# A change to a kernel

A Trainium2 kernel in raw Bass. Each change is traced through the code before it is run; then its result is given, and at the end why.

## The inputs

From the reference program:

~~~python
kernel_name = 'mk_macaron_d1_jaxref_r2_974712'
_drawn_inputs = setup_inputs
def setup_inputs(seed: int=0):
    np.random.seed(seed)
    _w = jnp.asarray
    def _L0_attn_setup():
        import jax, jax.numpy as jnp
        import numpy as np
        B, S, DIM, H = (2, 1024, 512, 16)
        D = DIM // H
        def _xavier(key, shape):
            a = float(np.sqrt(6.0 / (shape[0] + shape[1])))
            return jax.random.uniform(key, shape, minval=-a, maxval=a, dtype=jnp.float32)
        def _split_heads(t):
            b, s, _ = t.shape
            return t.reshape(b, s, H, D).transpose(0, 2, 1, 3).reshape(b * H, s, D)
        key = jax.random.key(seed)
        ks = jax.random.split(key, 8)
        x = jax.random.normal(ks[0], (B, S, DIM), dtype=jnp.float32)
        Wq = _xavier(ks[1], (DIM, DIM))
        Wk = _xavier(ks[2], (DIM, DIM))
        Wv = _xavier(ks[3], (DIM, DIM))
        Wo = _xavier(ks[4], (DIM, DIM))
        bq = jax.random.normal(ks[5], (DIM,), dtype=jnp.float32) * 0.02
        bk = jax.random.normal(ks[6], (DIM,), dtype=jnp.float32) * 0.02
        bv = jax.random.normal(ks[7], (DIM,), dtype=jnp.float32) * 0.02
        bo = jnp.zeros((DIM,), dtype=jnp.float32)
        return {'x': x, 'Wq': Wq, 'bq': bq, 'Wk': Wk, 'bk': bk, 'Wv': Wv, 'bv': bv, 'Wo': Wo, 'bo': bo}
    _L0_attn_in = _L0_attn_setup()
    def _L0_ffn_setup():
        import jax, jax.numpy as jnp
        import numpy as np
        B, S, D, E, H, K = (64, 1024, 512, 32, 2048, 8)
        key = jax.random.key(seed)
        k0, k1, k2, k3 = jax.random.split(key, 4)
        x = jax.random.normal(k0, (B, S, D), jnp.float32)
        gate_w = jax.random.normal(k1, (E, D), jnp.float32) * (1.0 / np.sqrt(D))
        gate_b = jnp.zeros((E,), jnp.float32)
        w1 = jax.random.normal(k2, (E, D + 1, H), jnp.float32) * (1.0 / np.sqrt(D + 1))
        w2 = jax.random.normal(k3, (E, H + 1, D), jnp.float32) * (1.0 / np.sqrt(H + 1))
        return {'x': x, 'gate_w': gate_w, 'gate_b': gate_b, 'w1': w1, 'w2': w2}
    _L0_ffn_in = _L0_ffn_setup()
    _d = {'L0_attn_x': _L0_attn_in['x'], 'L0_attn_Wq': _L0_attn_in['Wq'], 'L0_attn_bq': _L0_attn_in['bq'], 'L0_attn_Wk': _L0_attn_in['Wk'], 'L0_attn_bk': _L0_attn_in['bk'], 'L0_attn_Wv': _L0_attn_in['Wv'], 'L0_attn_bv': _L0_attn_in['bv'], 'L0_attn_Wo': _L0_attn_in['Wo'], 'L0_attn_bo': _L0_attn_in['bo'], 'L0_ffn_gate_w': _L0_ffn_in['gate_w'], 'L0_ffn_gate_b': _L0_ffn_in['gate_b'], 'L0_ffn_w1': _L0_ffn_in['w1'], 'L0_ffn_w2': _L0_ffn_in['w2']}
    _x0 = _d['L0_attn_x']
    _d['L0_attn_x'] = jax.random.normal(jax.random.fold_in(jax.random.key(seed), 1), (8, 1024, 512), dtype=_x0.dtype)
    del _x0
    return _d
def setup_inputs(seed=0):
    import zlib
    import numpy as np
    out = dict(_drawn_inputs(seed))
    spreads = {'L0_attn_bo': (0.0, 0.1), 'L0_ffn_gate_b': (0.0, 2.0)}
    factors = {'L0_attn_bq': 64.0, 'L0_attn_bk': 64.0, 'L0_attn_bv': 2.881}
    for name, (base, spread) in spreads.items():
        noise = np.random.default_rng([zlib.crc32(name.encode()), seed]).standard_normal(out[name].shape)
        drawn = base * np.exp(spread * noise) if base else spread * noise
        out[name] = jnp.asarray(drawn.astype(out[name].dtype))
    for name, factor in factors.items():
        out[name] = (out[name] * factor).astype(out[name].dtype)
    return out
~~~

## The kernel

This version passes the check below. Parts that the changes do not touch are left out, as marked.

~~~python
import concourse.bass as bass
from concourse import mybir
from contextlib import ExitStack
class Engine:
    def __init__(self, eng):
        self.eng, self.met = eng, {}
    def wait_ge(self, sem, value):
        if value > self.met.get(id(sem), 0):
            self.eng.wait_ge(sem, value)
            self.met[id(sem)] = value
    def dma_start(self, out, in_):
        return self.eng.dma_start(out, in_)
def macaron_block(nc, x, Wq, bq, Wk, bk, Wv, bv, Wo, bo, gate_w, gate_b, w1, w2, out):
    F = mybir.dt.float32
# ... lines 15 to 18 left out
    B, S, D, E, H = 8, 1024, 512, 32, 2048
    NT = B * S // 128
    LOWEST = -3.4028234663852886e38
# ... lines 22 to 32 stand in the diff
        SIZE = 57040
        CUT = 38272
        big = ctx.enter_context(nc.sbuf_tensor("big", [128, CUT], F))
        big2 = ctx.enter_context(nc.sbuf_tensor("big2", [128, SIZE - CUT], F))
        base = nc.sbuf_base - 4 * SIZE
        ps = ctx.enter_context(nc.psum_tensor("ps", [128, 8, 512], F))
        def sem(name):
            return ctx.enter_context(nc.semaphore(name))
# ... lines 41 to 47 left out
        SLOT = 4096
        w_at = 4 * SLOT
        xg_at = w_at + 3 * SLOT
        a = Area(xg_at + SLOT)
        m_at = a.at
        M = [a.take(2048).rearrange("p (h t) -> p h t", h=2) for _ in range(2)]
# ... lines 54 to 56 left out
        O = a.take(1024).rearrange("p (g n) -> p g n", g=2)
# ... lines 58 to 60 left out
        tri_at = a.at
# ... lines 62 to 68 stand in the diff
        os_at = a.at
        OS = [a.take(512) for _ in range(8)]
        hid_at = a.at
# ... lines 72 to 75 left out
        xs_at = a.at
        a.take(2048)
        oc_at = a.at
        a.take(2048)
        MT = a.take(256).rearrange("p (c e) -> p c e", c=8)
        assert a.at <= SIZE
        def at(p, n):
            t = Area(p)
            return t.take(n)
# ... lines 85 to 94 left out
        KH, KL, ATH, ATL = (halves(f"s{i}", wo_at + 512 * i, 512) for i in range(4))
# ... lines 96 to 104 left out
        X1 = [s.take(512) for _ in range(4)]
        PB = [s.take(1536).rearrange("p (u n) -> p u n", u=3) for _ in range(2)]
        X2, AT = s.take(512), s.take(512)
# ... lines 108 to 111 left out
        L = [at(xs_at, 1024), s.take(1024)]
        assert s.at == 4 * SLOT
        n3 = Area(hid_at)
        NX = 13
        XN3 = [n3.take(512) for _ in range(NX)]
# ... lines 117 to 125 left out
        XT4 = [at(p, 2048).rearrange("p (k t) -> p k t", k=4) for p in (wo_at, hid_at, ht_at)]
# ... lines 127 to 135 stand in the diff
        RS = [SM[:, 52 + i:53 + i] for i in range(4)]
        NHALF = SM[:, 56:57]
        GB = SM[:, 57:58]
        HALF = SM[:, 58:59]
        T8 = SM[:, 64:72]
        NMX = SM[:, 72:73]
        SUM = SM[:, 73:74]
        NM = [SM[:, 76 + i:77 + i] for i in range(2)]
        RSUM = SM[:, 74:75]
        DEN = SM[:, 80:96]
        RDEN = SM[:, 96:112]
        MVG = [SM[:, 112 + 8 * i:120 + 8 * i].rearrange("p (t m) -> p t m", m=2) for i in range(2)]
# ... lines 148 to 196 stand in the diff
            before[g] = max((h for h in range(g) if slot_of(h) == slot_of(g)), default=None)
# ... lines 198 to 216 left out
        def mm(o, l, r, start, stop):
            return nc.tensor.matmul(o, l, r, start=start, stop=stop, skip_group_check=True)
# ... lines 219 to 222 left out
        def tt(o, p, q, op):
            return nc.vector.tensor_tensor(o, p, q, op)
# ... lines 225 to 237 left out
        def select_pool(pool):
            pool.wait_ge(s_ht0, 4)
            nc.gpsimd.memset(SEL, 0.0).then_inc(s_selc, 1)
            for q in range(4):
                for v in range(4):
                    pool.wait_ge(s_selc, 1 + 4 * q + v)
                    nc.gpsimd.affine_select(out=SEL[:, 0:284], in_=SEL[:, 0:284], compare_op=ALU.not_equal, fill=1.0,
                                            base=28 + v - 1024 * q - 256 * v, pattern=[[-1, 284]],
                                            channel_multiplier=32).then_inc(s_selc, 1)
        def hidden_pool(pool, p):
# ... lines 248 to 251 left out
            else:
                pool.wait_ge(s_mtok, 16)
            for v in range(4):
# ... lines 255 to 261 stand in the diff
            act.wait_ge(s_cst, 7)
            nc.scalar.copy(UPTO, TRI).then_inc(s_tri, 1)
            nc.scalar.activation(AFTER, TRI, ACT.Identity, scale=-1.0, bias=1.0).then_inc(s_tri, 1)
        def topk_max(dve, e):
            R_ = quad(e % 8)
            if e < 8:
# ... lines 268 to 287 stand in the diff
            W = M[m][R_, b // 4, :]
            dve.wait_ge(s_exp, e + 1)
            nc.vector.reciprocal(RSUM[R_, :], SUM[R_, :]).then_inc(s_rsum, 1)
# ... lines 291 to 293 left out
        def merge_transpose_pe(pe, e, k):
# ... lines 295 to 297 left out
            for c in range(8):
                t = nc.tensor.transpose(ps[:, k, 32 * c:32 * c + 32],
                                        M[m][q:q + 32, b // 4, 128 * c:128 * c + 128], IDN[q:q + 32, q:q + 32])
            t.then_inc(s_mtr, 1)
# ... lines 302 to 309 stand in the diff
            pe.wait_ge(s_mt, e + 1)
# ... lines 311 to 325 left out
        def merge_end_dve(dve, e, k):
# ... lines 327 to 329 left out
            nc.vector.tensor_reduce(
                MG[:, :, 0:256].rearrange("p k (e b) -> p k e b", b=8)[:, :, :, e % 8],
                ps[:, k, :].rearrange("p (k q e) -> p k e q", k=4, q=4), AX.X, ALU.add).then_inc(s_mg, 1)
# ... lines 333 to 339 stand in the diff
                load_x(g)
# ... lines 341 to 390 left out
        def gate_act(act):
            act.wait_ge(s_gwT, 1)
            nc.scalar.copy(GT, ps[:, 0, 0:128].rearrange("p (k e) -> p k e", k=4)).then_inc(s_gt, 1)
            for g in range(-2, NG + 5):
                for j in range(4):
# ... lines 396 to 402 left out
                    if 0 <= g + 1 < NG:
                        h = g + 1
                        act.wait_ge(s_nm4, h + 1)
                        nc.scalar.activation(XLA[h % NX4][:, j, :], XLA[h % NX4][:, j, :], ACT.Identity,
                                             bias=NMG[h % 2][:, j:j + 1],
                                             scale=RSG[h % 2][:, j:j + 1]).then_inc(s_norm, 1)
                if 0 <= g - 1 < NG:
                    h = g - 1
# ... lines 411 to 417 stand in the diff
                for b in batch(g, 4):
# ... lines 419 to 469 left out
        def load_chunk(sp, g):
            e, part = (g // 4) % E, g % 4
            slot = slot_of(g)
            if part < 2:
                src = w1[e, 0:512, :].rearrange("(p k) n -> p k n", k=4)[:, 2 * part:2 * part + 2, :]
                dst = ring[slot].rearrange("p (k n) -> p k n", k=2)
            else:
                src = w2[e, 0:2048, :].rearrange("(j c i) n -> c j (i n)", j=4, i=4)[:, 2 * part - 4:2 * part - 2, :]
                dst = ring[slot].rearrange("p (j n) -> p j n", j=2)
            if before[g] is not None:
                sp.wait_ge(s_used, before[g] + 1)
            sp.dma_start(dst, src).then_inc(d_ring[slot], 16)
# ... lines 482 to 501 left out
        def load_xg(sp, h):
            sp.wait_ge(s_mtok, 4)
# ... lines 504 to 512 stand in the diff
                load_weight(sp, 1)
                load_xg(sp, 0)
                load_xg(sp, 1)
                load_weight(sp, 2)
# ... lines 517 to 527 stand in the diff
            for e in range(E):
                x, g = E * p + e, 4 * (E * p + e)
# ... lines 530 to 558 left out
                for j in range(4):
# ... lines 560 to 565 left out
                    if j % 2 == 1:
# ... lines 567 to 574 stand in the diff
            if p == 0:
# ... lines 576 to 604 left out
        def experts_dve(dve, p):
            dve.wait_ge(s_ht0, 4 * p + 4)
            for e in range(E):
# ... lines 608 to 615 left out
                if p == 0 and e == 0:
                    weights_dve(dve)
# ... lines 618 to 629 stand in the diff
            dve.wait_ge(d_b2, 64 * p + 64)
            for h in range(2):
                tt(O[:, h, :], ps[:, 6 + h, :], B2, ALU.add).then_inc(s_o, 1)
        def weights_pe(pe):
            for m in range(4):
                pe.wait_ge(d_wst[m % 2], 16 * (m // 2 + 1))
                for kt in range(4):
# ... lines 637 to 639 left out
                    for o in range(4):
                        t = nc.tensor.transpose(ps[:, 2 + u % 2, 128 * o:128 * o + 128],
# ... lines 642 to 648 stand in the diff
        def weights_act(act):
# ... lines 650 to 704 left out
        def ahead_dve(dve, t):
# ... lines 706 to 710 left out
            nc.vector.tensor_scalar(PST[t % 2][:, 2, :], ps[:, 2 + q % 2, :], STD[:, t:t + 1], None,
                                    ALU.mult).then_inc(s_ped, 1)
# ... lines 713 to 724 stand in the diff
                dve.wait_ge(s_och, h + 1)
                tt(OCL[h], ps[:, 4 + h, :].rearrange("p (k t) -> p k t", k=4), OCH[h].bitcast(F),
# ... lines 727 to 733 stand in the diff
            for h in range(2):
                act.wait_ge(s_ocT, h + 1)
                nc.scalar.copy(OCH[h], ps[:, 4 + h, :].rearrange("p (k t) -> p k t", k=4)).then_inc(s_och, 1)
# ... lines 737 to 758 left out
        def attention_sp(sp):
# ... lines 760 to 781 left out
            for n in range(-2, NT + 2):
                if 4 <= n + 3 < NT:
                    sp.wait_ge(s_x2, n)
# ... lines 785 to 794 stand in the diff
                m = n + 2
                if 0 <= m < NT and m % 8 == 7 and m // 8 + 2 < B:
                    sp.wait_ge(s_c, m + 1)
                    load_m(m // 8 + 2)
                if n == 1:
                    sp.wait_ge(s_ow, 6)
                    for g in range(4 * E, 4 * E + 3):
                        load_chunk(sp, g)
# ... lines 803 to 825 stand in the diff
                outer_pe(pe, v)
            pe.wait_ge(s_tri, 2)
            pe.wait_ge(s_wol, 1)
            for n in range(-2, NT + 9):
                live = 0 <= n < NT
                nxt = 0 <= n + 1 < NT
# ... lines 832 to 845 left out
                if live and c < 7:
# ... lines 847 to 852 left out
                    for g in range(4):
                        for r in range(4):
                            at_ = 128 * g + 32 * r
                            t = mm(ps[32 * r:32 * r + 32, 3, 32 * g:32 * g + 32], PB[i][:, 1, at_:at_ + 32],
                                   PB[i][:, 2, at_:at_ + 32], True, True)
                    t.then_inc(s_kv, 1)
# ... lines 859 to 865 stand in the diff
                            R_ = slice(32 * r, 32 * r + 32)
                            t = mm(ps[:, 4 + r, 128 * g:128 * g + 128], h4(KT)[R_, g, :], h4(QT)[R_, g, :], True, True)
# ... lines 868 to 885 left out
                if 0 <= n - 2 < NT:
# ... lines 887 to 889 left out
                    pe.wait_ge(s_L3, logged(n - 2))
                    transpose4(1, XN3[(n - 2) % NX]).then_inc(s_g3T, 1)
                m = n + 2
                if m < NT:
                    if live:
                        pe.wait_ge(s_st, 4 * n + 4)
                    b = m // 8
                    pe.wait_ge(d_ms[b % 2], 64 * (b // 2 + 1))
                    pe.wait_ge(d_os[b // 4], 16 * 16)
                    for u in range(4):
                        t = mm(ps[:, 4 + u, :], MS[b % 2][32 * u:32 * u + 32, 128 * (m % 8):128 * (m % 8) + 128],
# ... lines 901 to 940 left out
        def attention_act(act):
            center_act(act)
            act.wait_ge(s_xsl, NT)
# ... lines 944 to 954 stand in the diff
                    nc.scalar.copy(KT, ps[:, 0, :]).then_inc(s_kt, 1)
                    act.wait_ge(s_qtT, n + 1)
# ... lines 957 to 978 stand in the diff
                    nc.scalar.copy(XT3[(n - 2) % 4], ps[:, 1, :].rearrange("p (k t) -> p k t", k=4)).then_inc(s_xt3, 1)
                if live:
                    act.wait_ge(s_av, n + 1)
                    act.wait_ge(s_atl, n)
                    nc.scalar.copy(AT, ps[:, 3, :]).then_inc(s_at, 1)
# ... lines 984 to 996 stand in the diff
                    act.wait_ge(s_lg3, m // 4 + 1)
                    act.wait_ge(s_wt, 8 + m // 8 - 3)
# ... lines 999 to 1006 left out
        def attention_dve(dve):
# ... lines 1008 to 1021 stand in the diff
                c = n % 8
                gb, done = divmod(n - 10, 8)
                m = n + 1
                if nxt:
# ... lines 1026 to 1036 stand in the diff
                    if c:
                        dve.wait_ge(s_kva, kvs(n))
# ... lines 1039 to 1049 stand in the diff
                        dve.wait_ge(s_S, 4 * n + r + 1)
                        tt(h4(ST[:, r, :]), h4(ps[:, 4 + r, :]), TRI.unsqueeze(1).broadcast_to([128, 4, 128]),
                           ALU.mult).then_inc(s_st, 1)
                if 0 <= n - 1 < NT:
                    m = n - 1
                    dve.wait_ge(s_op, m + 1)
# ... lines 1056 to 1082 stand in the diff
                    topk_mask(dve, 8 + gb)
                if n >= 10 and done == 1:
                    topk_weights(dve, 8 + gb)
                if n >= 10 and done == 4:
# ... lines 1087 to 1196 stand in the diff
            sp = Engine(eng)
            gate_sp(sp)
# ... lines 1199 to 1204 stand in the diff
            consts_pool(pool)
            gate_pool(pool)
            keybias_pool(pool)
            hidden_pool(pool, 0)
# ... lines 1209 to 1217 stand in the diff
            consts_act(act)
# ... lines 1219 to 1255 left out
~~~

## The check

Each version is built for the chip and then run in the instruction-level simulator with its race detector on. The run must end, and the outputs must be finite and agree with the reference within bounds. A version can fail by a data race, a semaphore race, a deadlock, NaN or inf, wrong values, a read of memory that it has not written, or a refusal by the build. The simulator fills memory that was never written with NaN and refuses most reads of bytes that still belong to an earlier tile.

## Change 1, to the kernel above

~~~diff
--- before.py
+++ after.py
@@ -22,11 +22,9 @@
     EPS = 1e-5
     xtd = nc.dram_tensor("xt_scratch", (B * S // 512, 128, 4, 512), F).ap()
     pd = nc.dram_tensor("p_scratch", (NT, 128, 3, D), F).ap()
-    XW = D + E
-    xmd = nc.dram_tensor("x2_weight_scratch", (B * S, XW), F).ap()
+    x2d = nc.dram_tensor("x2_scratch", (B, S, D), F).ap()
     xs = x.rearrange("b (c p) d -> (b c) p d", p=128)
-    x2s = xmd.rearrange("(n p) d -> n p d", p=128)
-    outr = out.rearrange("b s d -> (b s) d")
+    x2s = x2d.rearrange("b (c p) d -> (b c) p d", p=128)
     outs = out.rearrange("b (c p) d -> (b c) p d", p=128)
     ctx = ExitStack()
     with ctx:
@@ -62,7 +60,6 @@
         a.take(256)
         GT = a.take(128).rearrange("p (k e) -> p k e", k=4)
         BK, BO = a.take(512), a.take(512)
-        sm_at = a.at
         SM = a.take(384)
         wo_at = a.at
         WO = a.take(2048).rearrange("p (k n) -> p k n", k=4)
@@ -127,9 +124,9 @@
         XLA = [at(p, 2048).rearrange("p (t d) -> p t d", t=4) for p in (*range(w_at, m_at, 2048), os_at, os_at + 2048)]
         NX4 = len(XLA)
         TILES = [[XLA[n // 4][:, n % 4, :] for n in range(4 * NX4)], XN3]
-        XS = [at(wo_at + XW * i, XW) for i in range(11)] + [at(xs_at + XW * i, XW) for i in range(5)]
-        PICK, RANK = M[0][:, 0, :], M[0][:, 1, :]
-        WT = [BK[:, 32 * i:32 * i + 32] for i in range(16)]
+        FX = [at(p, 2048).rearrange("p (r n) -> p r n", r=4)
+              for p in (*range(0, w_at, 2048), os_at, os_at + 2048, wo_at, m_at, xs_at, oc_at, w_at, w_at + 2048)]
+        assert len(FX) == NT // 4
         ST6 = [SM[:, 8 * i:8 * i + 6] for i in range(4)]
         MV = [SM[:, 32 + 4 * i:34 + 4 * i] for i in range(4)]
         VE = [SM[:, 48 + i:49 + i] for i in range(4)]
@@ -148,49 +145,48 @@
         VEG, RSG, NMG = ([SM[:, p + 4 * i:p + 4 + 4 * i] for i in range(2)] for p in (128, 136, 144))
         STD = SM[:, 160:224]
         BVT = SM[:, 224:228]
-        ROW0 = [SM[:, 232 + h:233 + h] for h in range(2)]
-        NONE = SM[:, 240:248]
-        EARLIER = SM[:, 256:384]
-        IDX = nc.alloc_sbuf_tensor_at("idx", [128, 16], mybir.dt.uint32, offset=base + 4 * (sm_at + 160))[:, :]
+        SX2 = [SM[:, 228 + i:229 + i] for i in range(2)]
+        SQ2 = [SM[:, 230 + i:231 + i] for i in range(2)]
+        SX1 = [SM[:, 6 + 8 * i:7 + 8 * i] for i in range(2)]
+        SQ1 = [SM[:, 22 + 8 * i:23 + 8 * i] for i in range(2)]
         NG = NT // 4
         def sem(name):
             return ctx.enter_context(nc.semaphore(name))
         def sems(name, n):
             return [sem(f"{name}{i}") for i in range(n)]
-        d_gw, d_bias, d_b1, d_b2 = (sem(n) for n in ("d_gw", "d_bias", "d_b1", "d_b2"))
+        d_gw, d_gb, d_bias, d_b1, d_b2 = (sem(n) for n in ("d_gw", "d_gb", "d_bias", "d_b1", "d_b2"))
         d_xg, d_ring, d_wst = sems("d_xg", NX4), sems("d_ring", 8), sems("d_wst", 2)
         d_xts, d_xgl, d_pst = sems("d_xts", 3), sems("d_xgl", 2), sems("d_pst", 2)
         d_os, d_ms, d_pb = sems("d_os", 2), sems("d_ms", 2), sems("d_pb", 4)
         d_x1, d_x2 = sems("d_x1", 4), sems("d_x2", 2)
-        d_mt, d_pick, d_fs = sem("d_mt"), sems("d_pick", 2), sem("d_fs")
-        s_rank, s_cnt, s_own, s_twt = (sem(n) for n in ("s_rank", "s_cnt", "s_own", "s_twt"))
+        d_fl, d_fs = sems("d_fl", 3), sem("d_fs")
         s_cst, s_selc, s_tri, s_gwT, s_gt, s_bk, s_ht0 = (sem(n) for n in (
             "s_cst", "s_selc", "s_tri", "s_gwT", "s_gt", "s_bk", "s_ht0"))
         s_bst4, s_bag4, s_ve4, s_std, s_rs4, s_nm4, s_norm, s_tp4, s_xt4a, s_xt4d, s_lg4, s_L4 = (sem(n) for n in (
             "s_bst4", "s_bag4", "s_ve4", "s_std", "s_rs4", "s_nm4", "s_norm", "s_tp4", "s_xt4a", "s_xt4d", "s_lg4",
             "s_L4"))
-        s_top, s_exp, s_rsum, s_wt, s_mtr, s_mt, s_mtok, s_pr3, s_mend, s_mg = (
-            sem(n) for n in ("s_top", "s_exp", "s_rsum", "s_wt", "s_mtr", "s_mt", "s_mtok",
+        s_max, s_rep, s_nmx, s_ne, s_exp, s_rsum, s_wt, s_mtr, s_mt, s_mtok, s_pr3, s_mend, s_mg = (
+            sem(n) for n in ("s_max", "s_rep", "s_nmx", "s_ne", "s_exp", "s_rsum", "s_wt", "s_mtr", "s_mt", "s_mtok",
                              "s_pr3", "s_mend", "s_mg"))
         s_used, s_hg, s_htT, s_ht, s_pt, s_sel, s_o = (sem(n) for n in (
             "s_used", "s_hg", "s_htT", "s_ht", "s_pt", "s_sel", "s_o"))
         s_wT, s_wth, s_wtl, s_bo, s_bo2, s_xsh, s_xsl, s_pu, s_pea, s_ped = (sem(n) for n in (
             "s_wT", "s_wth", "s_wtl", "s_bo", "s_bo2", "s_xsh", "s_xsl", "s_pu", "s_pea", "s_ped"))
-        s_oc, s_ocT, s_och, s_ocl, s_ow, s_os = (sem(n) for n in (
-            "s_oc", "s_ocT", "s_och", "s_ocl", "s_ow", "s_os"))
-        s_c, s_x1, s_tk, s_tq, s_tv, s_x1st, s_x1ag, s_x1ve, s_x1rs, s_x1b = (sem(n) for n in (
-            "s_c", "s_x1", "s_tk", "s_tq", "s_tv", "s_x1st", "s_x1ag", "s_x1ve", "s_x1rs", "s_x1b"))
-        s_kb, s_qe, s_ke, s_v, s_ktT, s_kt, s_qtT, s_qt, s_S, s_st, s_av, s_at = (sem(n) for n in (
-            "s_kb", "s_qe", "s_ke", "s_v", "s_ktT", "s_kt", "s_qtT", "s_qt", "s_S", "s_st", "s_av", "s_at"))
+        s_ost, s_oag, s_oc, s_ocT, s_och, s_ocl, s_ow, s_os = (sem(n) for n in (
+            "s_ost", "s_oag", "s_oc", "s_ocT", "s_och", "s_ocl", "s_ow", "s_os"))
+        s_c, s_x1, s_tk, s_tq, s_tv, s_x1sq, s_x1ve, s_x1rs, s_x1b = (sem(n) for n in (
+            "s_c", "s_x1", "s_tk", "s_tq", "s_tv", "s_x1sq", "s_x1ve", "s_x1rs", "s_x1b"))
+        s_eb, s_qb, s_qe, s_ke, s_v, s_ktT, s_kt, s_qtT, s_qt, s_S, s_st, s_av, s_at = (sem(n) for n in (
+            "s_eb", "s_qb", "s_qe", "s_ke", "s_v", "s_ktT", "s_kt", "s_qtT", "s_qt", "s_S", "s_st", "s_av", "s_at"))
         s_kh, s_kl, s_after, s_ath, s_atl, s_woh, s_wol = (sem(n) for n in (
             "s_kh", "s_kl", "s_after", "s_ath", "s_atl", "s_woh", "s_wol"))
         s_upto, s_pr, s_red, s_rcp, s_qn, s_kv, s_kva, s_nm = (sem(n) for n in (
             "s_upto", "s_pr", "s_red", "s_rcp", "s_qn", "s_kv", "s_kva", "s_nm"))
-        s_op, s_x2, s_x2st, s_x2ag, s_x2ve, s_x2rs, s_x2n, s_g3T, s_xt3, s_lg3, s_L3, s_fin, s_fout = (
-            sem(n) for n in ("s_op", "s_x2", "s_x2st", "s_x2ag", "s_x2ve", "s_x2rs", "s_x2n", "s_g3T", "s_xt3", "s_lg3",
+        s_op, s_x2, s_x2sq, s_x2ve, s_x2rs, s_x2n, s_g3T, s_xt3, s_lg3, s_L3, s_fin, s_fout = (
+            sem(n) for n in ("s_op", "s_x2", "s_x2sq", "s_x2ve", "s_x2rs", "s_x2n", "s_g3T", "s_xt3", "s_lg3",
                              "s_L3", "s_fin", "s_fout"))
         def slot_of(g):
-            return g % 4 if g < 4 * E else (4, 5, 6, 7, 2, 0, 1, 3)[g % 8]
+            return g % 4 if g < 4 * E else 4 + g % 4
         turn, turns = {}, [0] * 8
         before = {}
         for g in range(8 * E):
@@ -255,7 +251,7 @@
                 pool.wait_ge(s_ht0, 4 * p + v)
                 nc.gpsimd.memset(HT[v], 0.0).then_inc(s_ht0, 1)
         def keybias_pool(pool):
-            pool.wait_ge(d_bias, 16 * 11)
+            pool.wait_ge(d_bias, 16 * 7)
             pool.wait_ge(s_rs4, NG)
             nc.gpsimd.tensor_tensor(BK, BK, BQ, ALU.add).then_inc(s_bk, 1)
         def consts_act(act):
@@ -268,20 +264,21 @@
                 dve.wait_ge(s_L4, 2 * e + 2)
             else:
                 dve.wait_ge(s_L3, 8 * (e - 8) + 8)
-            nc.vector.max(T8[R_, :], L[e // 8][R_, :]).then_inc(s_top, 1)
+            nc.vector.max(T8[R_, :], L[e // 8][R_, :]).then_inc(s_max, 1)
         def topk_replace(dve, e):
             R_, b, m = quad(e % 8), e % 8, e // 8
-            dve.wait_ge(s_top, 4 * e + 1)
-            nc.vector.match_replace(M[m][R_, b // 4, :], T8[R_, :], L[e // 8][R_, :], LOWEST).then_inc(s_top, 1)
-            nc.vector.tensor_scalar(NMX[R_, :], T8[R_, 0:1], -1.0, None, ALU.mult).then_inc(s_top, 1)
+            dve.wait_ge(s_max, e + 1)
+            nc.vector.match_replace(M[m][R_, b // 4, :], T8[R_, :], L[e // 8][R_, :], LOWEST).then_inc(s_rep, 1)
+            nc.vector.tensor_scalar(NMX[R_, :], T8[R_, 0:1], -1.0, None, ALU.mult).then_inc(s_nmx, 1)
         def topk_mask(dve, e):
             R_, b, m = quad(e % 8), e % 8, e // 8
             W = M[m][R_, b // 4, :]
-            dve.wait_ge(s_top, 4 * e + 2)
-            tt(W, L[e // 8][R_, :], W, ALU.not_equal).then_inc(s_top, 1)
+            dve.wait_ge(s_rep, e + 1)
+            tt(W, L[e // 8][R_, :], W, ALU.not_equal).then_inc(s_ne, 1)
         def topk_exp(act, e):
             R_ = quad(e % 8)
-            act.wait_ge(s_top, 4 * e + 4)
+            act.wait_ge(s_nmx, e + 1)
+            act.wait_ge(s_ne, e + 1)
             nc.scalar.activation(L[e // 8][R_, :], L[e // 8][R_, :], ACT.Exp, bias=NMX[R_, :], accum_out=SUM[R_, :]).then_inc(s_exp, 1)
         def topk_weights(dve, e):
             R_, b, m = quad(e % 8), e % 8, e // 8
@@ -302,8 +299,6 @@
         def merge_transpose_act(act, e, k):
             act.wait_ge(s_mtr, e + 1)
             act.wait_ge(s_mtok, e)
-            if e > 8:
-                act.wait_ge(d_mt, 16 * (e - 8))
             nc.scalar.copy(MT, ps[:, k, 0:256].rearrange("p (c e) -> p c e", c=8)).then_inc(s_mt, 1)
         def merge_tokens_pe(pe, e, k):
             b, m = e % 8, e // 8
@@ -333,7 +328,7 @@
         def gate_sp(sp):
             sp.dma_start(GW, gate_w).then_inc(d_gw, 16)
             for r in range(4):
-                sp.dma_start(GB[32 * r:32 * r + 32, :], gate_b.rearrange("(e a) -> e a", a=1)).then_inc(d_bias, 16)
+                sp.dma_start(GB[32 * r:32 * r + 32, :], gate_b.rearrange("(e a) -> e a", a=1)).then_inc(d_gb, 16)
             def load_x(g):
                 sp.dma_start(XLA[g % NX4], xs[4 * g:4 * g + 4].rearrange("t p d -> p t d")).then_inc(d_xg[g % NX4], 16)
             for g in range(NX4):
@@ -411,7 +406,7 @@
                     b, i = h // 2, h % 2
                     q = 32 * (b % 4)
                     act.wait_ge(s_lg4, h + 1)
-                    act.wait_ge(d_bias, 16 * 11)
+                    act.wait_ge(d_gb, 64)
                     act.wait_ge(s_wt, b - 3)
                     nc.scalar.activation(L[0][q:q + 32, 512 * i:512 * i + 512], ps[q:q + 32, 4, :], ACT.Identity,
                                          bias=GB[q:q + 32, :]).then_inc(s_L4, 1)
@@ -504,9 +499,10 @@
             sp.wait_ge(s_xsl, 4 * h - 4)
             sp.wait_ge(d_xts[h % 3], 16 * (h // 3 + 1))
             sp.dma_start(XG[h % 2], xtd[h]).then_inc(d_xgl[h % 2], 16)
-        def store_mt(sp, b):
-            sp.wait_ge(s_mt, 8 + b + 1)
-            sp.dma_start(xmd[S * b:S * b + S, D:XW].rearrange("(c p) e -> p c e", p=128), MT).then_inc(d_mt, 16)
+        def load_fx(sp, i):
+            h, c = i // 8, i % 8
+            src = x2s[32 * h:32 * h + 32].rearrange("(r c) p d -> c p r d", r=4)[c]
+            sp.dma_start(FX[i], src).then_inc(d_fl[(i >= 8) + (i >= 14)], 16)
         def experts_sp(sp, p):
             if p == 0:
                 load_weight(sp, 0)
@@ -517,11 +513,16 @@
                 load_weight(sp, 3)
             for e in range(E):
                 for g in range(4 * E * p + 4 * e, 4 * E * p + 4 * e + 4):
-                    ahead = 8 if p else 4
-                    if (g + ahead) // (4 * E) == p:
-                        load_chunk(sp, g + ahead)
+                    if (g + 4) // (4 * E) == p:
+                        load_chunk(sp, g + 4)
                 if p == 0 and e % 2 == 1 and 2 <= e // 2 + 1 < NT // 4:
                     load_xg(sp, e // 2 + 1)
+                if p == 1 and 8 <= e < 20 and e % 2 == 0:
+                    load_fx(sp, 8 + (e - 8) // 2)
+            if p == 1:
+                for i in (14, 15):
+                    sp.wait_ge(s_used, 8 * E - 3)
+                    load_fx(sp, i)
         def experts_pe(pe, p):
             pe.wait_ge(d_b1, 64 * p + 64)
             pe.wait_ge(s_mg, 8 * p + 8)
@@ -567,8 +568,6 @@
                         t.then_inc(s_used, 1)
                 if p == 0 and e == 0:
                     weights_pe(pe)
-                if p == 1 and 1 <= e < 3:
-                    rank_pe(pe, e - 1)
             if p == 0:
                 ahead_pe(pe, NT - 2)
             scatter_pe(pe, p, 7)
@@ -618,12 +617,6 @@
                     split_dve(dve, 0)
                 if p == 0 and e:
                     ahead_dve(dve, 2 * e - 1)
-                if p == 1 and 1 <= e < 3:
-                    rank_dve(dve, e - 1)
-                if p == 1 and e < 2:
-                    pick_dve(dve, e)
-                if p == 1 and e >= 16:
-                    weight_dve(dve, e - 16)
             if p == 0:
                 ahead_dve(dve, NT - 2)
             dve.wait_ge(s_sel, 8 * p + 8)
@@ -642,7 +635,7 @@
                                                 WST[m % 2][:, o, 128 * kt:128 * kt + 128], IDN[:, :])
                     t.then_inc(s_wT, 1)
             pe.wait_ge(s_wth, 16)
-            pe.wait_ge(d_bias, 16 * 11)
+            pe.wait_ge(d_bias, 16 * 7)
             for g in range(4):
                 t = mm(ps[:, 2, :], BVT[:, g:g + 1].broadcast_to([128, 128]), WO[:, g, :], g == 0, g == 3)
             t.then_inc(s_bo, 1)
@@ -713,12 +706,12 @@
         def center_dve(dve):
             for h in range(2):
                 dve.wait_ge(s_o, h + 1)
-                nc.vector.bn_stats(ST6[h], O[:, h, :]).then_inc(s_oc, 1)
+                nc.vector.bn_stats(ST6[h], O[:, h, :]).then_inc(s_ost, 1)
             for h in range(2):
-                dve.wait_ge(s_oc, h + 1)
-                nc.vector.bn_aggr(MV[h], ST6[h]).then_inc(s_oc, 1)
+                dve.wait_ge(s_ost, h + 1)
+                nc.vector.bn_aggr(MV[h], ST6[h]).then_inc(s_oag, 1)
             for h in range(2):
-                dve.wait_ge(s_oc, h + 3)
+                dve.wait_ge(s_oag, h + 1)
                 nc.vector.tensor_scalar(OC[h], O[:, h, :], MV[h][:, 0:1], 0.5, ALU.subtract, ALU.mult).then_inc(s_oc, 1)
             ahead_dve(dve, NT - 1)
             for h in range(2):
@@ -727,7 +720,7 @@
                    ALU.subtract).then_inc(s_ocl, 1)
         def center_pe(pe):
             for h in range(2):
-                pe.wait_ge(s_oc, h + 5)
+                pe.wait_ge(s_oc, h + 1)
                 pe.wait_ge(s_pt, 8)
                 transpose4(4 + h, OC[h]).then_inc(s_ocT, 1)
         def center_act(act):
@@ -785,10 +778,7 @@
                     load_x1(n + 3)
                 if 0 <= n - 1 < NT:
                     sp.wait_ge(s_x2, n)
-                    sp.dma_start(x2s[n - 1][:, 0:D], X2).then_inc(d_x2[(n - 1) % 2], 16)
-                    sp.dma_start(outs[n - 1], X2).then_inc(d_x2[(n - 1) % 2], 16)
-                if n >= 13 and (n - 13) % 8 == 0 and n < NT:
-                    store_mt(sp, (n - 13) // 8)
+                    sp.dma_start(x2s[n - 1], X2).then_inc(d_x2[(n - 1) % 2], 16)
                 if 0 <= n and n + 4 < NT:
                     sp.wait_ge(s_av, n + 1)
                     load_p(n + 4)
@@ -803,23 +793,23 @@
                 if n == NT:
                     sp.wait_ge(s_pr, NT)
                     load_b1(sp)
-            sp.wait_ge(s_av, NT)
-            sp.wait_ge(s_op, NT)
-            load_chunk(sp, 4 * E + 3)
-            load_chunk(sp, 4 * E + 4)
-            sp.wait_ge(s_x2, NT)
-            load_chunk(sp, 4 * E + 5)
-            sp.wait_ge(s_x2n, NT)
-            sp.wait_ge(d_x2[0], 32 * (NT // 2))
-            sp.wait_ge(d_x2[1], 32 * (NT // 2))
-            load_chunk(sp, 4 * E + 6)
-            sp.wait_ge(s_lg3, NT // 4)
-            sp.wait_ge(s_wt, 16)
-            load_chunk(sp, 4 * E + 7)
-            store_mt(sp, 7)
+                    sp.wait_ge(s_av, NT)
+                    sp.wait_ge(d_x2[0], 16 * 16)
+                    sp.wait_ge(d_x2[1], 16 * 16)
+                    load_fx(sp, 0)
+                    load_fx(sp, 4)
+                if n == NT + 1:
+                    sp.wait_ge(s_op, NT)
+                    load_chunk(sp, 4 * E + 3)
+                    sp.wait_ge(s_x2n, NT)
+                    sp.wait_ge(d_x2[1], 16 * (NT // 2))
+                    for i in (1, 2, 3, 5, 6):
+                        load_fx(sp, i)
             sp.wait_ge(s_mg, 16)
             load_b2(sp)
-            sp.wait_ge(d_mt, 16 * B)
+            load_fx(sp, 7)
+            sp.wait_ge(d_x2[0], 16 * (NT // 2))
+            sp.wait_ge(d_x2[1], 16 * (NT // 2))
         def attention_pe(pe):
             center_pe(pe)
             for v in range(5):
@@ -859,7 +849,7 @@
                 if live:
                     pe.wait_ge(s_kt, n + 1)
                     pe.wait_ge(s_qt, n + 1)
-                    for s_ in (s_x1, s_tk, s_tq, s_tv):
+                    for s_ in (s_x1sq, s_tk, s_tq, s_tv):
                         pe.wait_ge(s_, min(n + 2, NT))
                     for g in range(4):
                         for r in range(4):
@@ -944,11 +934,17 @@
             nc.scalar.copy(WOH, WO).then_inc(s_woh, 1)
             for v in range(6):
                 outer_act(act, v)
+            act.wait_ge(s_bk, 1)
+            nc.scalar.activation(BK, BK, ACT.Exp).then_inc(s_eb, 1)
             for n in range(-2, NT + 9):
                 live = 0 <= n < NT
                 nxt = 0 <= n + 1 < NT
                 m = n + 1
                 gb, done = divmod(n - 10, 8)
+                if nxt:
+                    act.wait_ge(s_x1, m + 1)
+                    nc.scalar.activation(ps[:, 7, :], X1[m % 4], ACT.Square, bias=SX1[m % 2], scale=-float(D),
+                                         accum_out=SQ1[m % 2]).then_inc(s_x1sq, 1)
                 if live:
                     act.wait_ge(s_ktT, n + 1)
                     act.wait_ge(s_S, 4 * n)
@@ -957,22 +953,35 @@
                     act.wait_ge(s_av, n)
                     nc.scalar.copy(QT, ps[:, 1, :]).then_inc(s_qt, 1)
                 if nxt:
-                    act.wait_ge(s_tq, m + 1)
+                    act.wait_ge(s_tk, m + 1)
                     act.wait_ge(s_x1rs, m + 1)
-                    nc.scalar.activation(PB[m % 4][:, 0, :], PB[m % 4][:, 0, :], ACT.Exp,
-                                         scale=RS[m % 2]).then_inc(s_qe, 1)
-                    act.wait_ge(s_kb, m + 1)
-                    nc.scalar.activation(PB[m % 4][:, 1, :], PB[m % 4][:, 1, :], ACT.Exp).then_inc(s_ke, 1)
+                    nc.scalar.activation(PB[m % 4][:, 1, :], PB[m % 4][:, 1, :], ACT.Exp,
+                                         scale=RS[m % 2]).then_inc(s_ke, 1)
                     act.wait_ge(s_ke, m + 1)
                     act.wait_ge(s_wol, 1)
                     act.wait_ge(s_upto, m)
                     act.wait_ge(s_after, kvs(m))
                     nc.scalar.copy(KH, PB[m % 4][:, 1, :]).then_inc(s_kh, 1)
+                    act.wait_ge(s_tq, m + 1)
+                    nc.scalar.activation(PB[m % 4][:, 0, :], PB[m % 4][:, 0, :], ACT.Exp,
+                                         scale=RS[m % 2]).then_inc(s_qe, 1)
                     act.wait_ge(s_tv, m + 1)
                     nc.scalar.activation(PB[m % 4][:, 2, :], PB[m % 4][:, 2, :], ACT.Identity,
                                          scale=RS[m % 2]).then_inc(s_v, 1)
+                if 0 <= n - 2 < NT:
+                    t = n - 2
+                    act.wait_ge(s_nm, t + 1)
+                    nc.scalar.activation(XN3[t % NX], X2, ACT.Identity, bias=NM[t % 2],
+                                         scale=RS[2 + t % 2]).then_inc(s_x2n, 1)
                 if n >= 10 and done == 1:
                     topk_exp(act, 8 + gb)
+                if 0 <= n - 1 < NT:
+                    t = n - 1
+                    act.wait_ge(s_x2, t + 1)
+                    if t >= NX:
+                        act.wait_ge(s_mtok, 8 + (t - NX) // 8 + 1)
+                    nc.scalar.activation(XN3[t % NX], X2, ACT.Square, bias=SX2[t % 2], scale=-float(D),
+                                         accum_out=SQ2[t % 2]).then_inc(s_x2sq, 1)
                 if 0 <= n - 2 < NT:
                     act.wait_ge(s_g3T, n - 1)
                     act.wait_ge(s_lg3, (n - 2) // 4)
@@ -984,13 +993,6 @@
                     act.wait_ge(s_at, n + 1)
                     act.wait_ge(s_op, n)
                     nc.scalar.copy(ATH, AT).then_inc(s_ath, 1)
-                if 0 <= n - 1 < NT:
-                    m = n - 1
-                    act.wait_ge(s_nm, m + 1)
-                    if m >= NX:
-                        act.wait_ge(s_mtok, 8 + (m - NX) // 8 + 1)
-                    nc.scalar.activation(XN3[m % NX], X2, ACT.Identity, bias=NM[m % 2],
-                                         scale=RS[2 + m % 2]).then_inc(s_x2n, 1)
                 if 0 <= n - 2 < NT and (n - 2) % 4 == 3:
                     m = n - 2
                     q = 32 * (m // 8 % 4)
@@ -1008,14 +1010,6 @@
             center_dve(dve)
             dve.wait_ge(s_woh, 1)
             tt(WOL, WO, WOH.bitcast(F), ALU.subtract).then_inc(s_wol, 1)
-            dve.wait_ge(s_bk, 1)
-            def stats(i, src, s_src, s_st_, s_ag, s_ve, n):
-                dve.wait_ge(s_src, n + 1)
-                nc.vector.bn_stats(ST6[i], src).then_inc(s_st_, 1)
-                dve.wait_ge(s_st_, n + 1)
-                nc.vector.bn_aggr(MV[i], ST6[i]).then_inc(s_ag, 1)
-                dve.wait_ge(s_ag, n + 1)
-                nc.vector.tensor_scalar(VE[i], MV[i][:, 1:2], EPS, None, ALU.add).then_inc(s_ve, 1)
             for n in range(-2, NT + 9):
                 live = 0 <= n < NT
                 nxt = 0 <= n + 1 < NT
@@ -1026,11 +1020,11 @@
                     dve.wait_ge(s_c, m + 1)
                     dve.wait_ge(d_x1[m % 4], 16 * (m // 4 + 1))
                     nc.vector.scalar_tensor_tensor(out=X1[m % 4], in0=ps[:, 7, :], scalar=0.5, in1=X1[m % 4],
-                                                   op0=ALU.mult, op1=ALU.add).then_inc(s_x1, 1)
+                                                   op0=ALU.mult, op1=ALU.add,
+                                                   accum_out=SX1[m % 2]).then_inc(s_x1, 1)
                     dve.wait_ge(d_pb[m % 4], 16 * (m // 4 + 1))
                     for u, s_ in ((1, s_tk), (0, s_tq), (2, s_tv)):
                         tt(PB[m % 4][:, u, :], ps[:, 4 + u, :], PB[m % 4][:, u, :], ALU.add).then_inc(s_, 1)
-                    stats(m % 2, X1[m % 4], s_x1, s_x1st, s_x1ag, s_x1ve, m)
                 if live and c < 7:
                     dve.wait_ge(s_kv, kvs(n) + 1)
                     dve.wait_ge(s_av, n)
@@ -1039,11 +1033,6 @@
                         tt(KV[(c + 1) % 2], ps[:, 3, 0:128], KV[c % 2], ALU.add).then_inc(s_kva, 1)
                     else:
                         nc.vector.tensor_copy(KV[1], ps[:, 3, 0:128]).then_inc(s_kva, 1)
-                if nxt:
-                    dve.wait_ge(s_x1rs, m + 1)
-                    dve.wait_ge(s_tk, m + 1)
-                    nc.vector.scalar_tensor_tensor(out=PB[m % 4][:, 1, :], in0=PB[m % 4][:, 1, :], scalar=RS[m % 2],
-                                                   in1=BK, op0=ALU.mult, op1=ALU.add).then_inc(s_kb, 1)
                 if live:
                     dve.wait_ge(s_av, n)
                     for r in range(4):
@@ -1056,27 +1045,19 @@
                     dve.wait_ge(s_x1b, m + 1)
                     if m:
                         dve.wait_ge(s_x2n, m)
-                        dve.wait_ge(d_x2[(m - 1) % 2], 32 * ((m - 1) // 2 + 1))
-                    tt(X2, ps[:, 0, :], X1[m % 4], ALU.add).then_inc(s_x2, 1)
-                    stats(2 + m % 2, X2, s_x2, s_x2st, s_x2ag, s_x2ve, m)
+                        dve.wait_ge(d_x2[(m - 1) % 2], 16 * ((m - 1) // 2 + 1))
+                    nc.vector.scalar_tensor_tensor(out=X2, in0=ps[:, 0, :], scalar=1.0, in1=X1[m % 4], op0=ALU.mult,
+                                                   op1=ALU.add, accum_out=SX2[m % 2]).then_inc(s_x2, 1)
                 if nxt:
                     j = (n + 1) % 4
-                    Q3 = PB[j][:, 0, :].rearrange("p (h d) -> p h d", h=16)
                     dve.wait_ge(s_upto, n + 2)
-                    dve.wait_ge(s_qe, n + 2)
+                    dve.wait_ge(s_qb, n + 2)
                     tt(PR, ps[:, 2, :], PB[j][:, 0, :], ALU.mult).then_inc(s_pr, 1)
                     dve.wait_ge(s_pr, n + 2)
                     nc.vector.tensor_reduce(DEN, PR.rearrange("p (h d) -> p h d", h=16), AX.X, ALU.add).then_inc(s_red, 1)
                     dve.wait_ge(s_red, n + 2)
+                    dve.wait_ge(s_qn, n + 1)
                     nc.vector.reciprocal(RDEN, DEN).then_inc(s_rcp, 1)
-                    dve.wait_ge(s_rcp, n + 2)
-                    tt(Q3, Q3, RDEN.unsqueeze(2).broadcast_to([128, 16, 32]), ALU.mult).then_inc(s_qn, 1)
-                if 0 <= n - 1 < NT:
-                    m = n - 1
-                    dve.wait_ge(s_x2rs, m + 1)
-                    dve.wait_ge(s_x2n, m - 1)
-                    nc.vector.tensor_scalar(NM[m % 2], MV[2 + m % 2][:, 0:1], RS[2 + m % 2], -1.0, ALU.mult,
-                                            ALU.mult).then_inc(s_nm, 1)
                 if n >= 10 and done == 0:
                     topk_max(dve, 8 + gb)
                     topk_replace(dve, 8 + gb)
@@ -1087,110 +1068,71 @@
                     merge_end_dve(dve, 8 + gb, 3)
         def attention_pool(pool):
             pool.wait_ge(s_bo2, 1)
+            pool.wait_ge(s_eb, 1)
             for n in range(-2, NT + 2):
                 m = n + 1
                 if 0 <= m < NT:
+                    j = m % 4
+                    Q3 = PB[j][:, 0, :].rearrange("p (h d) -> p h d", h=16)
+                    pool.wait_ge(s_x1sq, m + 1)
+                    pool.wait_ge(s_atl, n)
+                    nc.gpsimd.tensor_scalar(VE[m % 2], SQ1[m % 2], 1.0 / D ** 3, EPS, ALU.mult,
+                                            ALU.add).then_inc(s_x1ve, 1)
                     pool.wait_ge(s_x1ve, m + 1)
-                    pool.wait_ge(s_x2rs, n - 2)
-                    pool.wait_ge(s_atl, n)
-                    for s_ in (s_kb, s_qe, s_v):
+                    for s_ in (s_ke, s_qe, s_v):
                         pool.wait_ge(s_, m - 1)
                     nc.gpsimd.tensor_tensor(RS[m % 2], VE[m % 2], NHALF, ALU.pow).then_inc(s_x1rs, 1)
                     pool.wait_ge(s_kh, m + 1)
                     pool.wait_ge(s_x1rs, m + 1)
-                    nc.gpsimd.tensor_tensor(KL, PB[m % 4][:, 1, :], KH.bitcast(F), ALU.subtract).then_inc(s_kl, 1)
-                    pool.wait_ge(s_x1st, m + 1)
+                    nc.gpsimd.tensor_tensor(KL, PB[j][:, 1, :], KH.bitcast(F), ALU.subtract).then_inc(s_kl, 1)
+                    pool.wait_ge(s_qe, m + 1)
                     pool.wait_ge(s_kl, m + 1)
-                    nc.gpsimd.tensor_tensor(X1[m % 4], X1[m % 4], BO, ALU.add).then_inc(s_x1b, 1)
+                    nc.gpsimd.tensor_tensor(PB[j][:, 0, :], PB[j][:, 0, :], BK, ALU.mult).then_inc(s_qb, 1)
+                    pool.wait_ge(s_qb, m + 1)
+                    nc.gpsimd.tensor_tensor(X1[j], X1[j], BO, ALU.add).then_inc(s_x1b, 1)
+                    pool.wait_ge(s_rcp, m + 1)
+                    pool.wait_ge(s_x1b, m + 1)
+                    nc.gpsimd.tensor_tensor(Q3, Q3, RDEN.unsqueeze(2).broadcast_to([128, 16, 32]),
+                                            ALU.mult).then_inc(s_qn, 1)
                 m = n - 1
                 if 0 <= m < NT:
+                    pool.wait_ge(s_x2sq, m + 1)
+                    pool.wait_ge(s_x2n, m - 1)
+                    pool.wait_ge(s_qn, min(n + 2, NT))
+                    nc.gpsimd.tensor_scalar(VE[2 + m % 2], SQ2[m % 2], 1.0 / D ** 3, EPS, ALU.mult,
+                                            ALU.add).then_inc(s_x2ve, 1)
                     pool.wait_ge(s_x2ve, m + 1)
-                    pool.wait_ge(s_x1b, min(n + 2, NT))
                     nc.gpsimd.tensor_tensor(RS[2 + m % 2], VE[2 + m % 2], NHALF, ALU.pow).then_inc(s_x2rs, 1)
+                    pool.wait_ge(s_x2rs, m + 1)
+                    nc.gpsimd.tensor_scalar(NM[m % 2], SX2[m % 2], RS[2 + m % 2], -1.0 / D, ALU.mult,
+                                            ALU.mult).then_inc(s_nm, 1)
                 if 0 <= n < NT:
                     pool.wait_ge(s_ath, n + 1)
-                    pool.wait_ge(s_x2rs, n)
+                    pool.wait_ge(s_nm, n)
                     nc.gpsimd.tensor_tensor(ATL, AT, ATH.bitcast(F), ALU.subtract).then_inc(s_atl, 1)
-        def rank_pool(pool):
-            pool.wait_ge(s_c, NT)
-            nc.gpsimd.iota(RANK, [[1, S]], base=1, channel_multiplier=0,
-                           allow_small_or_imprecise_dtypes=True).then_inc(s_rank, 1)
-            pool.wait_ge(s_rank, 1)
-            nc.gpsimd.memset(EARLIER, 1.0).then_inc(s_rank, 1)
-            pool.wait_ge(s_rank, 2)
-            nc.gpsimd.affine_select(out=EARLIER, in_=EARLIER, compare_op=ALU.is_ge, fill=0.0, base=-1,
-                                    pattern=[[1, 128]], channel_multiplier=-1).then_inc(s_rank, 1)
-            for q in range(3):
-                pool.wait_ge(s_rank, 3 + q)
-                nc.gpsimd.memset(EARLIER[32 * q:32 * q + 32, 32 * q + 32:128], 0.0).then_inc(s_rank, 1)
-            for h in range(2):
-                for q in range(4):
-                    pool.wait_ge(s_rank, 6 + 4 * h + q)
-                    nc.gpsimd.memset(ROW0[h][32 * q:32 * q + 32, :], float(S * (4 * h + q) - 1)).then_inc(s_rank, 1)
-        def pick_dve(dve, h):
-            dve.wait_ge(s_c, NT)
-            if h:
-                dve.wait_ge(s_own, 4)
-            nc.vector.tensor_scalar(PICK, M[1][:, h, :], 0.0, None, ALU.not_equal).then_inc(s_own, 1)
-        def rank_pe(pe, h):
-            pe.wait_ge(s_rank, 14)
-            pe.wait_ge(s_own, 7 * h + 1)
-            for i in range(2):
-                t = mm(ps[:, 2 + i, :], EARLIER, PICK[:, 512 * i:512 * i + 512], True, True)
-            t.then_inc(s_cnt, 1)
-        def rank_dve(dve, h):
-            n = 7 * h
-            dve.wait_ge(s_cnt, h + 1)
-            for i in range(2):
-                P_ = PICK[:, 512 * i:512 * i + 512]
-                nc.vector.scalar_tensor_tensor(out=P_, in0=ps[:, 2 + i, :], scalar=0.0, in1=P_, op0=ALU.is_equal,
-                                               op1=ALU.mult).then_inc(s_own, 1)
-            dve.wait_ge(s_own, n + 3)
-            tt(PICK, PICK, RANK, ALU.mult).then_inc(s_own, 1)
-            dve.wait_ge(s_own, n + 4)
-            nc.vector.max(T8, PICK).then_inc(s_own, 1)
-            dve.wait_ge(s_own, n + 5)
-            nc.vector.tensor_scalar(NONE, T8, 0.0, float(4 * B * S), ALU.is_equal, ALU.mult).then_inc(s_own, 1)
-            dve.wait_ge(s_own, n + 6)
-            nc.vector.scalar_tensor_tensor(out=IDX[:, 8 * h:8 * h + 8], in0=T8, scalar=ROW0[h], in1=NONE, op0=ALU.add,
-                                           op1=ALU.add).then_inc(s_own, 1)
-        def gather_pool(pool):
-            pool.wait_ge(d_mt, 16 * B)
-            for i in range(2):
-                pool.wait_ge(d_x2[i], 32 * (NT // 2))
-            pool.wait_ge(s_op, NT)
-            for i in range(16):
-                pool.wait_ge(s_own, 7 * (i // 8) + 7)
-                nc.gpsimd.indirect_dma_start(
-                    out=XS[i], out_offset=None, in_=xmd,
-                    in_offset=bass.IndirectOffsetOnAxis(ap=IDX[:, i:i + 1], axis=0),
-                    bounds_check=B * S - 1, oob_is_err=False).then_inc(d_pick[i // 8], 16)
-        def weight_dve(dve, i):
-            dve.wait_ge(d_pick[i // 8], 16 * 8)
-            nc.vector.transpose(WT[i], XS[i][:, D:XW]).then_inc(s_twt, 1)
+        def final_sp(sp):
+            for i in range(NT // 4):
+                h, c = i // 8, i % 8
+                dst = outs[32 * h:32 * h + 32].rearrange("(r c) p d -> c p r d", r=4)[c]
+                sp.wait_ge(s_fout, 4 * i + 4)
+                sp.dma_start(dst, FX[i]).then_inc(d_fs, 16)
+            sp.wait_ge(d_fs, 16 * (NT // 4))
         def final_pe(pe):
-            pe.wait_ge(s_twt, 16)
-            for i in range(16):
-                h = i // 8
-                pe.wait_ge(s_o, 3 + h)
-                pe.wait_ge(s_fout, i - 3)
-                for q in range(4):
-                    R_ = slice(32 * q, 32 * q + 32)
-                    t = mm(ps[R_, i % 4, :], WT[i][R_, :], O[R_, h, :], True, True)
+            pe.wait_ge(s_o, 4)
+            for i in range(NT // 4):
+                h, c = i // 8, i % 8
+                pe.wait_ge(s_fout, 4 * i - 4)
+                for r in range(4):
+                    R_ = slice(32 * r, 32 * r + 32)
+                    t = mm(ps[:, 4 * (i % 2) + r, :], M[1][R_, h, 128 * c:128 * c + 128], O[R_, h, :], True, True)
                 t.then_inc(s_fin, 1)
         def final_dve(dve):
-            for i in range(16):
+            for i in range(NT // 4):
                 dve.wait_ge(s_fin, i + 1)
-                nc.vector.scalar_tensor_tensor(out=XS[i][:, 0:D], in0=ps[:, i % 4, :], scalar=0.5,
-                                               in1=XS[i][:, 0:D], op0=ALU.mult, op1=ALU.add).then_inc(s_fout, 1)
-        def final_pool(pool):
-            for i in range(16):
-                pool.wait_ge(s_fout, i + 1)
-                nc.gpsimd.indirect_dma_start(
-                    out=outr, out_offset=bass.IndirectOffsetOnAxis(ap=IDX[:, i:i + 1], axis=0),
-                    in_=XS[i][:, 0:D], in_offset=None,
-                    bounds_check=B * S - 1, oob_is_err=False).then_inc(d_fs, 16)
-            pool.wait_ge(d_fs, 16 * 16)
+                dve.wait_ge(d_fl[(i >= 8) + (i >= 14)], 16 * (2 if i >= 14 else 6 if i >= 8 else 8))
+                for r in range(4):
+                    nc.vector.scalar_tensor_tensor(out=FX[i][:, r, :], in0=ps[:, 4 * (i % 2) + r, :], scalar=0.5,
+                                                   in1=FX[i][:, r, :], op0=ALU.mult, op1=ALU.add).then_inc(s_fout, 1)
         block = ctx.enter_context(nc.Block())
         @block.sync
         def _(eng):
@@ -1199,6 +1141,7 @@
             experts_sp(sp, 0)
             attention_sp(sp)
             experts_sp(sp, 1)
+            final_sp(sp)
         @block.gpsimd
         def _(eng):
             pool = Engine(eng)
@@ -1209,9 +1152,6 @@
             select_pool(pool)
             attention_pool(pool)
             hidden_pool(pool, 1)
-            rank_pool(pool)
-            gather_pool(pool)
-            final_pool(pool)
         @block.scalar
         def _(eng):
             act = Engine(eng)
~~~

### Trace

**Step 1. Hunks in order.**
- DRAM: `xmd` becomes `x2d`, and `outr` goes. `XS`, `PICK`, `RANK`, `WT`, `IDX`, `EARLIER` go. `FX` (16 tiles of 2048 words) arrives.
- SM columns: `SX1`, `SQ1`, `SX2`, `SQ2`. Semaphores: `d_gb`, `d_fl`, `s_x1sq`, `s_x2sq`, `s_eb`, `s_qb`, with top-k and center semaphores split.
- `slot_of`: phase 1 uses slots 4 to 7 only. `load_fx` and new waits in SP.
- Attention: layer-norm statistics move from VectorE `bn_stats` to accumulator outputs plus ACT `Square`. The key bias becomes a factor exp(BK) on q. GpSimd takes q scaling and NM.
- Final: dense over all tokens, banks 0 to 7, `FX` in, `outs` out.

**Step 2. SM columns.** `SX1` is columns 6 and 14, `SQ1` 22 and 30. `ST6` ends at 5, 13, 21, 29, and `MV` starts at 32. `SX2`/`SQ2` take 228 to 231 after `BVT` (224:228). Nothing overlaps. `FX` has 8+2+1+1+1+1+2 = 16 entries, matching the assert.

**Step 3. Variance.** `Square` with scale -512 and bias SX gives (SX - 512x)^2. The sum is D^2·sum((x-mean)^2) = D^3·var. `1.0 / D ** 3` plus EPS is the variance term. NM = SX·RS·(-1/D) = -mean·rstd. Both are right, in fp32 and not cancelling. ACT writing bank 7 as fp32 is a legal PSUM write.

**Step 4. Bias factor.** Old K was exp(rs·k + BK). The new K is exp(rs·k), and q is multiplied by exp(BK) per column. Every use pairs a K column with the same q column: `PR`, S, and the carried state. The results are equal. `s_bk` then `s_eb` then GpSimd `wait_ge(s_eb, 1)` orders BK.

**Step 5. WAR on the statistics.** Does X1(m) overwrite SX1[m%2] while ACT reads tile m-2? VectorE waits `s_c` m+1. PE issues that product after S(m-2), which waited `s_x1sq` ≥ m. For m = 2 that is `s_x1sq` ≥ 2. Closed. SQ1: ACT waited `s_x1rs` for m-1, which follows x1ve(m-2). SX2: VectorE waits `s_x2n` ≥ m, after nm(m-1).

**Step 6. Bank 7.** After X1(m), ACT writes bank 7. S(n) writes banks 4 to 7 after `s_x1sq`, `s_tk`, `s_tq`, `s_tv` ≥ n+2. The product for n+2 follows `s_st` 4n+4. At n = -1 PE is not live, and the product for m = 1 writes banks 4 to 7 with no printed wait there. The removed chain ran through `s_kb`, a VectorE op after tq and tv. The new `s_kl` chain reaches `s_x1sq` and `s_tk`, which covers banks 7 and 5, but tq and tv (banks 4, 6) are not named in it. The waits in lines 832 to 845 and 868 to 885 are left out, so this stays open.

**Step 7. GpSimd q path.** qe, qb, x1b, then qn after `s_rcp`. VectorE PR waits `s_qb` n+2, and the reciprocal waits `s_qn` n+1 before rewriting RDEN. x1b rewrites X1 after `s_x1sq`, and X2 waits `s_x1b`. RS[m%2] waits ke, qe and v of m-2. All consumers are named.

**Step 8. Deadlock.** At trip n VectorE X2(n-1) needs `s_x2n` n-1. ACT gives it at trip n from `s_nm` n-1, set by GpSimd at trip n-1. ACT x2sq(n-1) then waits X2(n-1), needing op(n-1), whose ATL GpSimd finished at trip n-1. GpSimd qn(n+1) needs rcp, which needs upto(n+1) and qb(n+1), both before it. First trip: GpSimd's m = n-1 is negative, so there are no waits. Last trip n = 65: x2n(63) from nm(63) at GpSimd n = 64, reached because `s_qn` is capped at NT. ACT's `s_mtok` wait for t ≥ 13 now precedes AT(n), but printed lines start batch 0's top-k at n = 10 and end its merge at n = 14. The PE merge trips are left out; no printed cycle follows.

**Step 9. Ring.** Chunks 128 to 131 go to slots 4 to 7, and 132 to 255 follow `s_used` ≥ g-3. Each slot has one load in flight. 131 is loaded after `s_av` and `s_op` NT, as its predecessor was.

**Step 10. FX 0 to 7, words 0 to 16383.** Is attention scratch dead? The old chunks freed slot 2 after av and op, slot 0 after x2, slot 1 after x2n and its store, slot 3 after lg3 and wt. FX0 and FX4 (slots 0, 2) follow `s_av` NT and `s_x2` 64, which implies op. FX1, 2, 3, 5 follow `s_x2n`. FX7 holds L[1] (15360 on) and waits `s_mg` 16. FX6 (12288 to 14335) waits `s_x2n` but not `s_lg3`, for which slot 3 formerly waited. If XT3 lay there it would race. Its placement is left out; the `XN3` area at `hid_at` is equally possible.

**Step 11. Source of FX.** FX i<8 reads tiles up to 31: 16 even and 16 odd stores, each semaphore ≥ 256. Stores are serial, because X2(m) waits store m-1, so partial counts from two stores cannot mix. FX 8 onward follows the full counts of 512.

**Step 12. FX 8 to 15.** os_at and wo_at are last read by products ordered before `s_x2` 64, and M[0] by the `load_m` loads that those products wait for. FX14 and FX15 lie in slot 4, whose last chunk is 252; `s_used` ≥ 253 covers it. `d_fl` totals are 8, 6 and 2 loads, waited in full (128, 96, 32); the Trainium skill's DMA page warns that two DMAs in flight on one semaphore can fill each other's count.

**Step 13. Final.** FX row r is tile 32h+8r+c. Batch 4h+r lies in quadrant r of M[1], half h, tokens 128c. The O rows match. The four row tiles write four separate banks, so the PSUM page's row-tile collision does not arise. PE waits `s_fout` 4i-4 before reusing the set, and `s_o` 4 covers banks 6 and 7. The stores wait `s_fout` 4i+4. `d_gb` 64 and `d_bias` 7 sum to the former 11.

**Step 14. Weighing.** Formulas, counts and printed orders close. The riskiest new access is FX6 over slot 3, with the n = -1 product next. `sp.wait_ge(s_x2n, NT)` closes the first only if no later buffer sits there; lines left out decide both. No printed line shows a failure, so a pass is forecast, with a data race as the main alternative.

Verdict before the run: it passes the check (chance of passing: 64 in 100).

### Result

The version failed with a data race.

~~~text
PsumBankConflict: PSUM bank conflict (core 0): PE WRITE(ps) and the earlier DVE READ(ps) both use PSUM bank 4, partitions 0-31, and nothing orders them: the earlier instruction is DVE instruction #427 and engine PE is only synchronized with DVE instructions through #426.
Prior Instruction I-7462 : DVE TensorTensor out=[dt.float32@big_set+4096:[[38272, 128], [1, 512]]] in=[dt.float32@ps_set+2048:[[4096, 128], [1, 512]], dt.float32@big_set+4096:[[38272, 128], [1, 512]]] op=AluOpType.add  update:S[s_tq]++1
Current Instruction I-14674 :  PE Matmult out=[dt.float32@ps_set+2048:[[4096, 128], [1, 512]]] in=[dt.float32@big2_set+6144:[[18768, 32], [1, 512]], dt.float32@big_set+128:[[38272, 32], [1, 128]]] start_tensor_calc=True stop_tensor_calc=True tile_size=(32, 128) tile_position=(0, 0) 
~~~

## Trying a fix

Step 6 found this fault. The prior access is DVE #427, the first tile's `s_tq` add, reading bank 4; PE's n = -1 product, stationary offset 128, writes that bank knowing DVE only through #426, the `s_tk` add. The not-live trip must wait for tile 0's four readers of banks 4 to 7.

~~~diff
--- before.py
+++ after.py
@@ -884,4 +884,7 @@
                     if live:
                         pe.wait_ge(s_st, 4 * n + 4)
+                    else:
+                        for s_ in (s_x1sq, s_tk, s_tq, s_tv):
+                            pe.wait_ge(s_, m)
                     b = m // 8
                     pe.wait_ge(d_ms[b % 2], 64 * (b // 2 + 1))
~~~

For m = 0 the waits ask for zero and vanish; for m = 1 they ask for one count each, given by work on tile 0 that needs the earlier product and loads and nothing that PE issues after this product, so no cycle forms. Live trips already wait for these four semaphores before S. The remaining risk is a fault this one hid, chiefly FX6, which is loaded over slot 3 without the old `s_lg3` wait; where XT3 lies is left out. Chance of passing: 66 in 100.

The patched version passed the check.

The run confirms that ordering the second product behind the four waits removes the message; the patched version was not run on a chip. It is a cure and keeps the whole change. The waits for `s_tq` and `s_tv` give up an overlap that was never safe. The four readers are VectorE's; `s_x1sq` stands for the reader of bank 7, because ScalarE's `Square`, which writes that bank, waits for `s_x1`. The bank 6 half was not tested alone.

## Why change 1 failed

The rule comes from the message and the PSUM page of the Trainium skill: a TensorE write and a VectorE read of one bank and quadrant need an order, because overlapping they raise `PSUM_COLLISION`. Before the change `s_kb`, a VectorE operation after tq and tv, carried both to the `Exp` of K, and so likely on through KH and KL to PE. Whether a chip would overlap them is unclear, since the ACT chain takes time.

The trace in hindsight. Step 6 reached the exact place: "the product for m = 1 writes banks 4 to 7 with no printed wait there", and "tq and tv (banks 4, 6) are not named in it". Its wording is slightly loose, since `d_ms` and `d_os` waits are printed, but neither speaks of VectorE.

The error is in step 14, which ranked the FX6 overlay above this and forecast a pass although the n = -1 trip was still open. The printed diff argued against that: it deletes the `s_kb` operation, adds `act.wait_ge(s_tk, m + 1)`, moves the wait for `s_tq` behind the copy into `KH` (which step 6 did not mention), and leaves the product's `if live:` guard alone. A removed chain with no printed replacement should have outranked a placement that was only possible.

The FX6 suspicion of steps 10 and 14 showed no fault in the run: the patched version leaves `for i in (1, 2, 3, 5, 6):` as it was, and it passed the check.

To carry over. When a change removes an operation whose semaphore implied that earlier PSUM accesses of its engine were done, list each bank those accesses touched and find what else orders another engine's next access to it, starting with prologue trips where a guard such as `if live:` skips the usual one.
